# Five stacked graph layers with gated graph convolution and masked attention

A Trainium2 kernel in raw Bass, and a series of changes to it. Each change is traced through the code, then its result is given.

The kernel takes 3327 nodes as 26 blocks of 128 rows and walks each block in 7 column chunks of up to 512 (14 steps in layer 1, which passes over the chunks twice). SP loads and stores, PE transposes a chunk into a ring of `turn_ps` slots, ACT and DVE split it into `turned_hi` and `turned_lo`, and PE multiplies both into PSUM sums. The row buffers `row_in[k]` and `row[k]` alternate by block parity k. In layer 1 the attention weights of the next block are made in `row[k]` by a chain of `positive_part` (ACT), `add_right` (Pool), `exponential` (ACT) and `masked` (DVE) while the current block is multiplied. Order between engines, and between dependent instructions of one engine, comes from counting semaphores such as `turned`, `hi_done`, `raw_done`, `arg_done`, `exp_done` and `ready`.

## The inputs

The reference program's inputs, by name, type and shape:

~~~text
x: float32 [3327, 256]
adj: float32 [3327, 3327]
L1_gnn_W_sa: float32 [256, 256]
L1_gnn_a_sa: float32 [1, 512]
L1_gnn_W_gcnb: float32 [256, 256]
L1_gnn_b_gcnb: float32 [256]
L1_gnn_Wa: float32 [1, 512]
L1_gnn_ba: float32 [1]
L1_gnn_Wb: float32 [1, 512]
L1_gnn_bb: float32 [1]
L2_gnn_Wq: float32 [256, 256]
L2_gnn_bq: float32 [256]
L2_gnn_Wk: float32 [256, 256]
L2_gnn_bk: float32 [256]
L2_gnn_Wv: float32 [256, 256]
L2_gnn_bv: float32 [256]
L3_gnn_W_stack: float32 [2, 256, 512]
~~~

## The kernel

This version passes the check below. Parts that the changes do not touch are left out, as marked.

~~~python
from contextlib import ExitStack
import concourse.bass as bass
from concourse import mybir
P = 128
D = 256
DC = D // P
N = 3327
NB = -(-N // P)
NP = NB * P
CW = 512
NCH = -(-NP // CW)
GSTEPS = 2 * NCH
LN_EPS = 1e-5
SIGMOID_FROM = -87.0
LOW = -3.0e38
F32 = mybir.dt.float32
F32R = mybir.dt.float32r
ALU = mybir.AluOpType
ACT = mybir.ActivationFunctionType
AX = mybir.AxisListType
SCORES_AT = [(0, 1), (2, 3), (4,), (5,), (6,), (), ()]
ADJ_FIRST = 4
MASKS_POOL = 4
COUNTS_AT = [(4,), (5, 2), (6, 3), (), (), (), ()]
COUNTS_AT_2 = {5: 0, 6: 1}
assert [c for cs in SCORES_AT for c in cs] == list(range(NCH))
def width(c):
    return min(CW, NP - c * CW)
def live(c):
    return min(CW, N - c * CW)
def cols(c, w):
    return slice(c * CW, c * CW + w)
def wait_past(engine, semaphore, value):
    if isinstance(value, int) and value <= 0:
        return
    engine.wait_ge(semaphore, value)
def blocks(engine, slot):
    pairs = NB // 2
    for k in range(2):
        slot(0, k)
    with engine.Fori(1, pairs - 1) as half:
        for k in range(2):
            slot(half, k)
    for k in range(2):
        slot(pairs - 1, k)
PIECES = [0, 4, 13, 24, 26]
HALF_NB = NB // 2
def prep_blocks(engine, slot, tail=(), arrive=lambda piece: None):
    arrive(0)
    for b in range(4):
        slot(b // 2, b % 2, 0)
        for step in tail[b] if b < len(tail) else ():
            step()
    arrive(1)
    with engine.Fori(2, 6) as half:
        for k in range(2):
            slot(half, k, 0)
    slot(6, 0, 0)
    arrive(2)
    slot(6, 1, 1)
    with engine.Fori(7, 12) as half:
        for k in range(2):
            slot(half, k, 1)
    arrive(3)
    for k in range(2):
        slot(12, k, 1)
def following(half, k):
    return (half, 1) if k == 0 else (half + 1, 0)
def previous(half, k):
    return (half, 0) if k == 1 else (half - 1, 1)
def chunk_after(half, k, c, steps=NCH, by=1):
    if c + by < steps:
        return half, k, c + by
    return None if is_last(half, k) else (*following(half, k), c + by - steps)
# ... lines 75 to 81 left out
AHEAD = 2
TURNS = {(NCH, 2): lanes(2 * NCH, 2), (NCH, 3): lanes(2 * NCH, 3, (5, NCH + 5)),
         (GSTEPS, 3): lanes(2 * GSTEPS, 3, (2 * GSTEPS - 1,))}
def stream(half, k, c, steps=NCH, ring=2):
    lane, ago = TURNS[steps, ring]
    return steps * (2 * half + k) + c, lane[steps * k + c], ago[steps * k + c]
def is_last(half, k):
    return isinstance(half, int) and 2 * half + k == NB - 1
def graph_layers(nc, x, adj, eye, w_sa, a_sa, w_gcnb, b_gcnb, gate_w, gate_b, w_q, w_k, w_v, b_q, b_k,
                 b_v, w_stack, out):
    with ExitStack() as ctx:
        def sb(name, shape, dt=F32):
            return ctx.enter_context(nc.sbuf_tensor(name, shape, dt))
        def sem(name):
            return ctx.enter_context(nc.semaphore(name))
        def sems(name):
            return [sem(f"{name}{k}") for k in range(2)]
        ps = ctx.enter_context(nc.psum_tensor("ps", [P, 8, CW], F32))
# ... lines 100 to 104 left out
        def turned_h_ps(n):
            return ps[:, 6 if n < 2 else 7, 0:D]
# ... lines 107 to 151 left out
        def dram(name, shape):
            return nc.dram_tensor(name, shape, F32, kind="Internal").ap()
# ... lines 154 to 157 left out
        def st(k, a, w=1):
            return stat[k][:, a:a + w]
# ... lines 160 to 196 left out
        def alone(engine):
            engine.wait_ge(consts_in, 16)
        def wait_adj(engine, s, half, k, c):
            part_in = s["adj_in"] if c < ADJ_FIRST else s["adj_rest"]
            engine.wait_ge(part_in[k], 16 * (half + 1 + s["half0"]))
        @block.sync
        def _(sp):
            sp.dma_start(ident[:], eye).then_inc(consts_in, 16)
            def at(array, b):
                if isinstance(b, int):
                    return array[b]
                view = array[bass.ds(b, 1)]
                names = " ".join("cde"[:len(array.shape) - 2])
                return view.rearrange(f"o p {names} -> (o p) {names}")
            def load_adj(s, half, k, before=lambda part: None):
                b = 2 * half + k
                for part_of, (lo, hi) in enumerate(((0, ADJ_FIRST * CW), (ADJ_FIRST * CW, NP))):
                    before(part_of)
                    part_in = (s["adj_in"], s["adj_rest"])[part_of]
                    sp.dma_start(row_in[k][:, lo:hi], at(adj_rows, b)[:, lo:hi]).then_inc(part_in[k], 16)
            def load_piece(tiles, array, i, semaphore):
                sp.dma_start(tiles, array[PIECES[i]:PIECES[i + 1]].rearrange("b p c n -> p b c n"))\
                  .then_inc(semaphore[i], 16)
            def load_ht_piece(n, i):
                tile = i // 2
                lo, hi = (D * (PIECES[i + e] - tile * HALF_NB) for e in range(2))
                load_piece(row[tile][:, lo:hi].rearrange("p (b c n) -> p b c n", c=DC, n=P), ht_mid[n - 1], i,
                           phases[n]["ht_piece"])
            def load_h_piece(i):
                b0, b1 = PIECES[i], PIECES[i + 1]
                sp.dma_start(values[:, b0:b1, 1, :].bitcast(F32), h_mid[0][b0:b1].rearrange("b p d -> p b d"))\
                  .then_inc(phases[1]["h_piece"][i], 16)
            def layer_loads(n, base_from, ht_from, stores, freed_by, per, freed_after, extra_from=None,
                            next_weights=lambda: None):
                s = phases[n]
# ... lines 232 to 234 left out
                    def before(part_of):
                        sp.wait_ge(s[freed_by], per * (b - 2) + freed_after[part_of])
# ... lines 237 to 246 left out
                def store(half, k):
# ... lines 248 to 252 left out
                    for tile, array in stores:
                        sp.dma_start(at(array, b), tile[k][:]).then_inc(s["stored"][k], 16)
                def stored_until(b):
                    for k in range(2):
                        sp.wait_ge(s["stored"][k], 16 * len(stores) * ((b + 1 - k) // 2))
                if ht_from is not None:
                    sp.wait_ge(s["prep_mm"], NB)
                    for k in range(2):
                        load_ht(0, k)
                def slot(half, k):
# ... lines 263 to 268 left out
                    if final and k == 1 and n < 4:
                        next_weights()
                        sp.wait_ge(s["turned"], steps * (NB - 1))
                        stored_until(PIECES[2])
                        load_ht_piece(n + 1, 0)
# ... lines 274 to 287 left out
                if n < 4:
                    sp.wait_ge(s["turned"], steps * NB)
                    stored_until(PIECES[3])
                    load_ht_piece(n + 1, 2)
                if n == 0:
                    load_h_piece(2)
                store(NB // 2 - 1, 1)
                if n < 4:
                    stored_until(NB)
                    load_ht_piece(n + 1, 3)
                if n == 0:
                    load_h_piece(3)
            for i in range(2):
                of_i = slice(i * HALF_NB, (i + 1) * HALF_NB)
                sp.dma_start(h_0[i], x[of_i].rearrange("b p d -> p b d")).then_inc(phases[0]["x_in"][i], 16)
                load_adj(phases[0], 0, i)
            s = phases[1]
            rows_of = "(c p) n -> p c n"
            sp.dma_start(mix_cols, w_gcnb.rearrange(rows_of, p=P)).then_inc(s["wts_in"], 16)
            sp.dma_start(sa_cols[:, :, 0:D], w_sa.rearrange(rows_of, p=P)).then_inc(s["wts_in"], 16)
            sp.dma_start(a_left, a_sa[:, 0:D]).then_inc(s["wts_in"], 16)
            sp.dma_start(a_right, a_sa[:, D:2 * D]).then_inc(s["wts_in"], 16)
            sp.dma_start(bias_row[:], b_gcnb).then_inc(s["wts_in"], 16)
            sp.dma_start(gate_cols[:], gate_w).then_inc(s["wts_in"], 16)
            sp.dma_start(gate_bias[:], gate_b).then_inc(s["wts_in"], 16)
            sp.dma_start(bias_col[:, 0, :], b_q).then_inc(s["wts_in"], 16)
            sp.dma_start(bias_col[:, 1, :], b_k).then_inc(s["wts_in"], 16)
            by_chunk = (ADJ_FIRST, NCH)
            layer_loads(0, x, None, [(new_x, x_mid[0]), (new_h, h_mid[0]), (new_ht, ht_mid[0])],
                        "ready", NCH, by_chunk)
            def weights_2():
                sp.wait_ge(phases[1]["arg_done"], NCH * NB)
                s = phases[2]
                for i, w in ((1, w_k), (2, w_v)):
                    sp.dma_start(weights[:, :, i * D:(i + 1) * D], w.rearrange(rows_of, p=P)).then_inc(s["wts_in"], 16)
                sp.dma_start(value_bias, b_v).then_inc(s["wts_in"], 16)
            layer_loads(1, x_mid[0], ht_mid[0], [(new_x, x_mid[1]), (new_ht, ht_mid[1])],
                        "turned", GSTEPS, (GSTEPS, GSTEPS), next_weights=weights_2)
            sp.wait_ge(phases[1]["mix_mm"], NB)
            sp.dma_start(weights[:, :, 0:D], w_q.rearrange(rows_of, p=P)).then_inc(phases[2]["wq_in"], 16)
            def weights_3(n):
                def load():
                    sp.wait_ge(phases[n - 1]["query_mm"], NB)
                    sp.dma_start(weights[:, :, 0:2 * D], w_stack[n - 3].rearrange(rows_of, p=P))\
                      .then_inc(phases[n]["wts_in"], 16)
                return load
            layer_loads(2, x_mid[1], ht_mid[1], [(new_x, x_mid[2]), (new_h, h_mid[1]), (new_ht, ht_mid[2])],
                        "score_out", NCH, by_chunk, next_weights=weights_3(3))
            layer_loads(3, h_mid[1], ht_mid[2], [(new_x, h_mid[2]), (new_ht, ht_mid[3])],
                        "ready", NCH, by_chunk, next_weights=weights_3(4))
# ... lines 338 to 341 left out
        def _(pe):
            pe.wait_ge(consts_in, 16)
            def turn(s, src, g, c, source_ready):
# ... lines 345 to 347 left out
                for i in range(width(c) // P):
                    mm = pe.transpose(turn_ps[j][:, i * P:(i + 1) * P], src[:, c * CW + i * P:c * CW + (i + 1) * P],
                                      ident[:])
                mm.then_inc(s["turned"], 1)
            def multiply(s, bank, vals, g, c):
                value, j, _ = g
# ... lines 354 to 362 left out
            def turn_h(s, half, k):
                pe.wait_ge(s["h_done"], 2 * half + k + 1)
                src = new_x[k] if s["layer"] == 3 else new_h[k]
                for i in range(DC):
                    mm = pe.transpose(turned_h_ps(s["layer"])[:, i * P:(i + 1) * P], src[:, i * P:(i + 1) * P], ident[:])
                mm.then_inc(s["h_turned"], 1)
            s = phases[0]
            pe.wait_ge(s["prep_lo"], NB + s["block0"])
            def turn_row(s, half, k, c, ring=2):
                turn(s, row[k], stream(half, k, c, ring=ring), c,
                     lambda: pe.wait_ge(s["ready"], NCH * (2 * half + k) + c + 1))
            def layer0(half, k):
                b = 2 * half + k
                wait_past(pe, s["sums_read"], b - 1 + s["block0"])
                for c in range(NCH):
                    if after := chunk_after(half, k, c, by=AHEAD):
# ... lines 379 to 382 left out
            for c in range(AHEAD):
                turn_row(s, 0, 0, c, ring=3)
            blocks(pe, layer0)
            s = phases[1]
            pe.wait_ge(s["wts_set"], 1)
            def stage_wait(s, half, k):
                b = 2 * half + k
                pe.wait_ge(s["stage_set"], b + 1 + s["block1"])
                if isinstance(half, int) and b < 2:
                    if b == 1:
                        pe.wait_ge(s["sums_read"], s["block0"])
                    return
                pe.wait_ge(s["prep_lo"], b - 1 + s["block0"])
            def prep1(half, k, tile):
                stage_wait(s, half, k)
                for i in range(DC):
                    pe.matmul(prep_b_ps[k][:, 0:D + 1], ht_in[k][:, i, :], sa_cols[:, i, :], start=(i == 0),
                              stop=(i == DC - 1))
                for i in range(DC):
                    mm = pe.matmul(prep_a_ps[k][:, 0:P], right_cols[:, i, :], ht_in[k][:, i, :],
                                   start=(i == 0), stop=(i == DC - 1))
                mm.then_inc(s["prep_mm"], 1)
            prep_blocks(pe, prep1, [[], [], [lambda: turn_h(phases[0], *end)]])
            pe.wait_ge(s["prep_lo"], NB + s["block0"])
            def turn_step(half, k, g):
                if g < NCH:
# ... lines 409 to 413 left out
            def layer1(half, k):
                b = 2 * half + k
                wait_past(pe, s["sums_read"], b - 1 + s["block0"])
                for g in range(GSTEPS):
                    if after := chunk_after(half, k, g, GSTEPS, AHEAD):
                        turn_step(*after)
                    if g < NCH:
                        multiply(s, sum_ps[k], values, stream(half, k, g, GSTEPS, 3), g)
                    else:
                        multiply(s, score_ps[k], values2, stream(half, k, g, GSTEPS, 3), g - NCH)
                    if not (isinstance(half, int) and b == 0):
                        if g == 3:
                            turn_ts(*previous(half, k))
                        if g == 5:
                            mix(*previous(half, k))
                        if g == 13:
                            turn_h(s, *previous(half, k))
            def turn_ts(half, k):
                s = phases[1]
                wait_past(pe, s["h_out"], 2 * half + k)
                pe.wait_ge(s["ts_done"], 2 * half + k + 1)
                for i in range(DC):
                    mm = pe.transpose(small_ps[:, i * P:(i + 1) * P], side2[k][:, i * P:(i + 1) * P], ident[:])
                mm.then_inc(s["ts_turned"], 1)
            def mix(half, k):
                s = phases[1]
                pe.wait_ge(s["ts_out"], 2 * half + k + 1)
                pe.wait_ge(s["ht_in"][k], 16 * (half + 1 + s["half1"]))
# ... lines 442 to 454 left out
            for n in (2, 3, 4):
                s = phases[n]
                key_at = D
                value_at = 2 * D if n == 2 else 0
                pe.wait_ge(s["wts_in"], 16 * (3 if n == 2 else 1))
                def prep(half, k, tile):
                    stage_wait(s, half, k)
                    for o in range(DC):
                        for i in range(DC):
                            pe.matmul(prep_a_ps[k][:, o * P:(o + 1) * P],
                                      weights[:, i, key_at + o * P:key_at + (o + 1) * P], ht_in[k][:, i, :],
                                      start=(i == 0), stop=(i == DC - 1))
                    for i in range(DC):
                        mm = pe.matmul(prep_b_ps[k][:, 0:D], ht_in[k][:, i, :],
                                       weights[:, i, value_at:value_at + D], start=(i == 0), stop=(i == DC - 1))
                    mm.then_inc(s["prep_mm"], 1)
                last_turn = lambda: turn_h(phases[n - 1], *end)
                if n == 2:
# ... lines 473 to 475 left out
                prep_blocks(pe, prep, tail)
                pe.wait_ge(s["prep_lo"], NB + s["block0"])
                if n == 2:
                    pe.wait_ge(s["wq_in"], 16)
# ... lines 480 to 505 left out
                def attend(half, k):
                    b = 2 * half + k
                    wait_past(pe, s["sums_read"], b - 1 + s["block0"])
                    for c in range(NCH):
                        if not is_last(half, k):
# ... lines 511 to 521 left out
        def _(act):
            def hi_part(s, g, c):
                value, j, ago = g
                act.wait_ge(s["turned"], value + 1)
                wait_past(act, s["multiplied"], value - ago + 1)
                act.activation(turned_hi[j][:, 0:width(c)], turn_ps[j][:, 0:width(c)], ACT.Copy)\
                   .then_inc(s["hi_done"], 1)
            def side_copy(s, half, k):
                b = 2 * half + k
                steps = GSTEPS if s["layer"] == 1 else NCH
                act.wait_ge(s["multiplied"], steps * (b + 1))
                wait_past(act, s["sums_read"], b - 1 + s["block0"])
                if s["layer"] == 1:
                    act.activation(new_h[k][:], score_ps[k][:, D:2 * D], ACT.Copy)
                act.activation(side[k][:], sum_ps[k][:, D:2 * D], ACT.Copy).then_inc(s["side_done"], 1)
            def ht_copy(s, half, k):
                b = 2 * half + k
                act.wait_ge(s["h_turned"], b + 1)
                stores = {0: 3, 1: 2, 2: 3, 3: 2}[s["layer"]]
                wait_past(act, s["stored"][k], 16 * stores * half)
                act.activation(new_ht[k][:].rearrange("p c n -> p (c n)"), turned_h_ps(s["layer"]), ACT.Copy)\
                   .then_inc(s["h_out"], 1)
            s = phases[0]
            for i in range(2):
                of_i = slice(i * HALF_NB, (i + 1) * HALF_NB)
                act.wait_ge(s["prep_h"], i + 1)
                act.activation(values[:, of_i, 0, :], h_0[i], ACT.Relu).then_inc(s["prep_hi"], HALF_NB)
            def count(half, k, c):
                b = 2 * half + k
# ... lines 551 to 556 left out
                wait_adj(act, s, half, k, c)
                wait_past(act, s["turned"], NCH * (b - 2) + c + 1)
                act.activation(tile, row_in[k][:, cols(c, width(c))], ACT.Relu).then_inc(s["relu_done"], 1)
                act.wait_ge(s["relu_done"], (NCH - MASKS_POOL) * b + c - MASKS_POOL + 1)
                act.activation(tile, tile, ACT.Sign, accum_out=part[k][:, 0, c:c + 1])\
                   .then_inc(s["count_done"], 1)
            for a in range(NCH):
                count(0, 0, a)
            act.wait_ge(s["prep_lo"], NB)
            def layer0(half, k):
                b = 2 * half + k
# ... lines 568 to 587 left out
            s = phases[1]
            def prep1(half, k, tile):
                b = 2 * half + k
                act.activation(values[:, bass.ds(b, 1), 0, :].rearrange("p o d -> p (o d)"),
                               values[:, bass.ds(b, 1), 1, :].rearrange("p o d -> p (o d)").bitcast(F32), ACT.Copy)
                act.wait_ge(s["prep_mm"], b + 1)
                alone(act)
                act.activation(s_right[:, bass.ds(b * P, P)], prep_a_ps[k][:, 0:P], ACT.Copy)
                act.activation(values2[:, bass.ds(b, 1), 0, :].rearrange("p o d -> p (o d)"),
                               prep_b_ps[k][:, 0:D], ACT.Copy).then_inc(s["prep_hi"], 1)
            prep_blocks(act, prep1, [[], [], [lambda: ht_copy(phases[0], *end)]],
                        lambda i: act.wait_ge(s["h_piece"][i], 16))
            act.wait_ge(s["prep_lo"], NB + s["block0"])
            def positive_part(half, k, c):
                b = 2 * half + k
                if c == 0:
                    act.wait_ge(s["left_here"], b + 1)
                wait_past(act, s["turned"], GSTEPS * (b - 2) + NCH + c + 1)
                act.activation(row[k][:, cols(c, width(c))], s_right[:, cols(c, width(c))], ACT.Relu,
                               bias=st(k, 26), scale=99.0).then_inc(s["raw_done"], 1)
            def exponential(half, k, c):
                b = 2 * half + k
                act.wait_ge(s["arg_done"], NCH * b + c + 1)
                act.activation(row[k][:, cols(c, width(c))], row[k][:, cols(c, width(c))], ACT.Exp,
                               bias=st(k, 27), scale=-0.01).then_inc(s["exp_done"], 1)
            for c in range(NCH):
                positive_part(0, 0, c)
            for c in range(NCH):
                exponential(0, 0, c)
            def ts_copy(half, k):
                s = phases[1]
                act.wait_ge(s["ts_turned"], 2 * half + k + 1)
                act.activation(fold[k][:].rearrange("p c n -> p (c n)"), small_ps, ACT.Copy).then_inc(s["ts_out"], 1)
            def gate_exp(half, k):
                s = phases[1]
                act.wait_ge(s["gate_arg"], 2 * half + k + 1)
                act.activation(st(k, 2, 2), st(k, 0, 2), ACT.Exp, scale=-1.0).then_inc(s["gate_exp"], 1)
            def sig_tanh(half, k):
                s = phases[1]
                act.wait_ge(s["sig_arg"], 2 * half + k + 1)
                act.activation(side[k][:], side2[k][:], ACT.Tanh, scale=0.5).then_inc(s["sig_tanh"], 1)
            def layer1(half, k):
                b = 2 * half + k
                for g in range(GSTEPS):
                    if after := chunk_after(half, k, g, GSTEPS, AHEAD):
                        hi_part(s, stream(*after, GSTEPS, 3), after[2] % NCH)
                    if not is_last(half, k):
                        if g < NCH:
                            positive_part(*following(half, k), g)
                        else:
                            exponential(*following(half, k), g - NCH)
                    if not (isinstance(half, int) and b == 0):
                        prev = previous(half, k)
                        if g == 0:
                            side_copy(s, *prev)
                        if g == 3:
                            ts_copy(*prev)
                        if g == 6:
                            gate_exp(*prev)
                        if g == 9:
                            sig_tanh(*prev)
                        if g == 13:
                            ht_copy(s, *prev)
            for g in range(AHEAD):
                hi_part(s, stream(0, 0, g, GSTEPS, 3), g)
            blocks(act, layer1)
            side_copy(s, *end)
            for n in (2, 3, 4):
                s = phases[n]
                def prep(half, k, tile):
                    b = 2 * half + k
                    if n == 2:
                        act.wait_ge(s["prep_fold"], b + 1)
                        key_src, value_src = prep_fold[k]
                    else:
                        act.wait_ge(s["prep_mm"], b + 1)
                        key_src = prep_a_ps[k].rearrange("p (c n) -> p c n", c=DC)
                        value_src = prep_b_ps[k][:, 0:D]
                    alone(act)
                    act.activation(keys[:, :, 0, bass.ds(b * P, P)], key_src, ACT.Copy)
                    act.activation(values[:, bass.ds(b, 1), 0, :].rearrange("p o d -> p (o d)"), value_src,
                                   ACT.Copy).then_inc(s["prep_hi"], 1)
                last_copy = lambda: ht_copy(phases[n - 1], *end)
                if n == 2:
# ... lines 672 to 687 left out
                query_hi_part(0, 1)
                def exponential(half, k, c):
                    b = 2 * half + k
                    if c == 0:
                        act.wait_ge(s["top"], b + 1)
                    act.activation(row[k][:, cols(c, live(c))], row[k][:, cols(c, live(c))], ACT.Exp,
                                   bias=st(k, 1), accum_out=part[k][:, 1, c:c + 1])\
                       .then_inc(s["ready"] if n == 2 else s["exp_done"], 1)
                def attend(half, k):
                    b = 2 * half + k
# ... lines 698 to 717 left out
        def _(dve):
            nc.vector.memset(minus_half[:], -0.5).then_inc(consts_set, 1)
            nc.vector.memset(plus_half[:], 0.5).then_inc(consts_set, 1)
            def chained(semaphore, before):
                done = [0]
                def link(instruction):
                    done[0] += 1
                    instruction.then_inc(semaphore, 1)
                    dve.wait_ge(semaphore, before + done[0])
                return link
            def lo_part(s, g, c):
                value, j, ago = g
                dve.wait_ge(s["hi_done"], value + 1)
                wait_past(dve, s["multiplied"], value - ago + 1)
                dve.tensor_tensor(turned_lo[j][:, 0:width(c)], turn_ps[j][:, 0:width(c)],
                                  turned_hi[j][:, 0:width(c)].bitcast(F32), ALU.subtract).then_inc(s["lo_done"], 1)
            def take_wait(k, column):
                dve.memset(spare[k][:, column:column + 1], 0.0)
            def variance(link, src, k, semaphore):
                link(dve.bn_stats(st(k, 4, 6), src))
                take_wait(k, NCH)
                link(dve.bn_aggr(st(k, 10, 2), st(k, 4, 6)))
                dve.tensor_scalar(st(k, 12), st(k, 11), LN_EPS, None, ALU.add).then_inc(semaphore, 1)
            def relu_norm(link, src, k, rstd_ready, semaphore):
                rstd_ready()
                link(dve.tensor_scalar(new_h[k][:], src, st(k, 10), st(k, 13), ALU.subtract, ALU.mult))
                dve.tensor_scalar(new_h[k][:], new_h[k][:], 0.0, None, ALU.max).then_inc(semaphore, 1)
# ... lines 745 to 782 left out
            def degree_count(half, k):
                b = 2 * half + k
                dve.wait_ge(s["count_done"], NCH * (b + 1))
                dve.tensor_reduce(st(k, 14), part[k][:, 0, :], AX.X, ALU.add).then_inc(s["inverse"], 1)
            def inverse_norm(half, k):
                b = 2 * half + k
                link = chained(s["chain"], 2 * b)
                dve.wait_ge(s["root"], b + 1)
                link(dve.tensor_scalar(st(k, 16), st(k, 15), 1e-12, None, ALU.max))
                link(dve.reciprocal(st(k, 16), st(k, 16)))
            def incidence(half, k, c):
                w = width(c)
                dve.scalar_tensor_tensor(out=row[k][:, cols(c, w)], in0=row[k][:, cols(c, w)], scalar=st(k, 16),
                                         in1=row_in[k][:, cols(c, w)], op0=ALU.mult, op1=ALU.add,
                                         accum_out=part[k][:, 1, c:c + 1]).then_inc(s["ready"], 1)
            def epilogue0_sums(half, k):
# ... lines 799 to 801 left out
                link(dve.reciprocal(st(k, 18), st(k, 17)))
                dve.wait_ge(s["side_done"], b + 1 + s["block0"])
                wait_stores(s, 3, half, k)
                dve.tensor_tensor(new_x[k][:], sum_ps[k][:, 0:D], side[k][:], ALU.add).then_inc(s["sums_read"], 1)
            def epilogue0(half, k):
                b = 2 * half + k
                link = chained(s["chain2"], 6 * b + 2)
                dve.wait_ge(s["base_in"][k], 16 * (half + 1 + s["half0"]))
                dve.wait_ge(s["sums_read"], b + 1 + s["block0"])
                link(dve.scalar_tensor_tensor(out=new_x[k][:], in0=new_x[k][:], scalar=st(k, 18), in1=base[k][:],
                                              op0=ALU.mult, op1=ALU.add))
                variance(link, new_x[k][:], k, s["var"])
            def wait_stores(s, stores, half, k):
                wait_past(dve, s["stored"][k], 16 * stores * half)
            def epilogue_h(s, half, k, per):
                b = 2 * half + k
                link = chained(s["chain2"], per * b + per - 1)
                relu_norm(link, new_x[k][:], k, lambda: dve.wait_ge(s["rstd"], b + 1), s["h_done"])
# ... lines 820 to 846 left out
            s = phases[1]
            def prep1(half, k, tile):
                b = 2 * half + k
                dve.wait_ge(s["prep_hi"], b + 1 + s["block0"])
                dve.tensor_scalar(s_left[:, bass.ds(b, 1), 0], prep_b_ps[k][:, D:D + 1], 99.0, None, ALU.mult)
                dve.tensor_scalar(s_left[:, bass.ds(b, 1), 1], prep_b_ps[k][:, D:D + 1], -0.01, None, ALU.mult)
                dve.tensor_tensor(values[:, bass.ds(b, 1), 1, :].rearrange("p o d -> p (o d)"),
                                  values[:, bass.ds(b, 1), 1, :].rearrange("p o d -> p (o d)").bitcast(F32),
                                  values[:, bass.ds(b, 1), 0, :].rearrange("p o d -> p (o d)").bitcast(F32),
                                  ALU.subtract)
                dve.tensor_tensor(values2[:, bass.ds(b, 1), 1, :].rearrange("p o d -> p (o d)"),
                                  prep_b_ps[k][:, 0:D],
                                  values2[:, bass.ds(b, 1), 0, :].rearrange("p o d -> p (o d)").bitcast(F32),
                                  ALU.subtract).then_inc(s["prep_lo"], 1)
            prep_blocks(dve, prep1, [[lambda: epilogue_h(phases[0], *end, 6)]])
            def masked(half, k, c):
                b = 2 * half + k
                w = width(c)
                wait_adj(dve, s, half, k, c)
                dve.wait_ge(s["exp_done"], NCH * b + c + 1)
                dve.scalar_tensor_tensor(out=row[k][:, cols(c, w)], in0=row_in[k][:, cols(c, w)], scalar=0.0,
                                         in1=row[k][:, cols(c, w)], op0=ALU.not_equal, op1=ALU.mult,
                                         accum_out=part[k][:, 0, c:c + 1]).then_inc(s["ready"], 1)
            def left(half, k):
                dve.tensor_scalar(st(k, 26, 2), s_left[:, bass.ds(2 * half + k, 1), :]
                                  .rearrange("p o t -> p (o t)"), 1.0, None, ALU.mult).then_inc(s["left_here"], 1)
            dve.wait_ge(s["prep_lo"], NB + s["block0"])
            left(0, 0)
            for c in range(NCH):
                masked(0, 0, c)
            for g in range(AHEAD):
                lo_part(s, stream(0, 0, g, GSTEPS, 3), g)
            PER1 = 14
            def sums1(half, k):
                b = 2 * half + k
                link = chained(s["chain2"], PER1 * b)
                dve.wait_ge(s["side_done"], b + 1 + s["block0"])
                dve.tensor_tensor(side2[k][:], sum_ps[k][:, 0:D], side[k][:], ALU.add).then_inc(s["ts_done"], 1)
                wait_stores(s, 2, half, k)
                dve.tensor_tensor(new_x[k][:], score_ps[k][:, 0:D], new_h[k][:], ALU.add).then_inc(s["sums_read"], 1)
                link(dve.tensor_reduce(st(k, 14), part[k][:, 0, :], AX.X, ALU.add))
                link(dve.tensor_scalar(st(k, 15), st(k, 14), 1e-5, None, ALU.add))
                link(dve.reciprocal(st(k, 16), st(k, 15)))
            def gates1(half, k):
                s = phases[1]
                b = 2 * half + k
                dve.wait_ge(s["mix_mm"], b + 1)
                link = chained(s["chain2"], PER1 * b + 3)
                link(dve.tensor_tensor(st(k, 0, 2), mix_ps[:, D:D + 2], gate_bias[:], ALU.add))
                dve.tensor_scalar(st(k, 0, 2), st(k, 0, 2), SIGMOID_FROM, None, ALU.max).then_inc(s["gate_arg"], 1)
                link(dve.tensor_tensor(side2[k][:], mix_ps[:, 0:D], bias_row[:], ALU.add))
            def mixed1(half, k):
# ... lines 899 to 906 left out
                dve.scalar_tensor_tensor(out=side2[k][:], in0=new_x[k][:], scalar=st(k, 24), in1=side2[k][:],
                                         op0=ALU.mult, op1=ALU.add).then_inc(s["sig_arg"], 1)
            def result1(half, k):
                s = phases[1]
                b = 2 * half + k
                link = chained(s["chain2"], PER1 * b + 9)
                dve.wait_ge(s["sig_tanh"], b + 1)
                dve.wait_ge(s["base_in"][k], 16 * (half + 1 + s["half0"]))
                link(dve.tensor_scalar(new_x[k][:], side[k][:], 0.5, 0.5, ALU.mult, ALU.add))
                link(dve.tensor_tensor(new_x[k][:], new_x[k][:], base[k][:], ALU.add))
                variance(link, new_x[k][:], k, s["var"])
            def layer1(half, k):
                b = 2 * half + k
                if not is_last(half, k):
                    left(*following(half, k))
                for g in range(GSTEPS):
                    if g > NCH and not is_last(half, k):
                        masked(*following(half, k), g - NCH - 1)
                    if g == GSTEPS - 1 and not is_last(half, k):
                        masked(*following(half, k), NCH - 1)
                    if after := chunk_after(half, k, g, GSTEPS, AHEAD):
                        lo_part(s, stream(*after, GSTEPS, 3), after[2] % NCH)
                    if not (isinstance(half, int) and b == 0):
                        prev = previous(half, k)
                        if g == 1:
                            sums1(*prev)
                        if g == 6:
                            gates1(*prev)
                        if g == 7:
                            mixed1(*prev)
                        if g == 10:
                            result1(*prev)
                        if g == 12:
                            epilogue_h(s, *prev, PER1)
            blocks(dve, layer1)
            sums1(*end)
            for n in (2, 3, 4):
                s = phases[n]
                if n == 2:
                    dve.wait_ge(s["wts_in"], 3 * 16)
                def prep(half, k, tile):
                    b = 2 * half + k
                    if n == 2:
                        dve.wait_ge(s["prep_mm"], b + 1)
                        wait_past(dve, s["prep_hi"], b - 1 + s["block0"])
                        key_src, value_src = prep_fold[k]
                        dve.tensor_tensor(key_src, prep_a_ps[k].rearrange("p (c n) -> p c n", c=DC),
                                          bias_col[:, 1, :, None].broadcast_to((P, DC, P)), ALU.add)
                        dve.tensor_tensor(value_src, prep_b_ps[k][:, 0:D], value_bias, ALU.add)\
                           .then_inc(s["prep_fold"], 1)
                    else:
                        key_src = prep_a_ps[k].rearrange("p (c n) -> p c n", c=DC)
                        value_src = prep_b_ps[k][:, 0:D]
                    dve.wait_ge(s["prep_hi"], b + 1 + s["block0"])
                    dve.tensor_tensor(keys[:, :, 1, bass.ds(b * P, P)], key_src,
                                      keys[:, :, 0, bass.ds(b * P, P)].bitcast(F32), ALU.subtract)
                    dve.tensor_tensor(values[:, bass.ds(b, 1), 1, :].rearrange("p o d -> p (o d)"), value_src,
                                      values[:, bass.ds(b, 1), 0, :].rearrange("p o d -> p (o d)").bitcast(F32),
                                      ALU.subtract).then_inc(s["prep_lo"], 1)
                if n == 2:
                    tail = [[lambda: gates1(*end)], [lambda: mixed1(*end)], [lambda: result1(*end)],
                            [lambda: epilogue_h(phases[1], *end, PER1)]]
                elif n == 3:
                    tail = [[lambda: epilogue_h(phases[2], *end, 6)]]
                else:
                    tail = []
                prep_blocks(dve, prep, tail)
                for k in range(2):
                    dve.memset(row[k][:, N:NP], 0.0)
                def query_fold_part(half, k):
                    b = 2 * half + k
                    dve.wait_ge(s["query_mm"], b + 1)
                    dve.tensor_tensor(fold[k][:], small_ps.rearrange("p (c n) -> p c n", c=DC),
                                      bias_col[:, 0, :, None].broadcast_to((P, DC, P)), ALU.add)\
                       .then_inc(s["query_fold"], 1)
                def query_lo_part(half, k):
                    b = 2 * half + k
                    dve.wait_ge(s["query_hi"], b + 1)
                    if n == 2:
# ... lines 986 to 991 left out
                def score_out(half, k, c):
# ... lines 993 to 995 left out
                    dve.wait_ge(s["score_mm"], NCH * b + c + 1)
                    wait_past(dve, s["turned"], NCH * (b - 2) + c + 1)
                    top = part[k][:, 0, c:c + 1]
                    if n == 2:
# ... lines 1000 to 1007 left out
                def row_top(half, k):
                    b = 2 * half + k
                    dve.wait_ge(s["score_out"], NCH * (b + 1))
                    link = chained(s["chain"], b)
                    link(dve.tensor_reduce(st(k, 0), part[k][:, 0, :], AX.X, ALU.max))
                    dve.tensor_scalar(st(k, 1), st(k, 0), -1.0, None, ALU.mult).then_inc(s["top"], 1)
                def weigh(half, k, c):
                    b = 2 * half + k
# ... lines 1016 to 1032 left out
                def epilogue(half, k):
# ... lines 1034 to 1036 left out
                    link(dve.reciprocal(st(k, 18), st(k, 17)))
                    dve.wait_ge(s["side_done"], b + 1 + s["block0"])
                    dve.wait_ge(s["base_in"][k], 16 * (half + 1 + s["half0"]))
                    if n < 4:
# ... lines 1041 to 1043 left out
                    dve.tensor_tensor(new_x[k][:], sum_ps[k][:, 0:D], side[k][:], ALU.add)\
                       .then_inc(s["sums_read"], 1)
                    dve.wait_ge(s["sums_read"], b + 1 + s["block0"])
                    link(dve.scalar_tensor_tensor(out=new_x[k][:], in0=new_x[k][:], scalar=st(k, 18),
                                                  in1=base[k][:], op0=ALU.mult, op1=ALU.add))
# ... lines 1049 to 1057 left out
                    dve.wait_ge(s["extra_in"][k], 16 * (half + 1))
                    dve.tensor_tensor(new_x[k][:], new_x[k][:], side2[k][:], ALU.add).then_inc(s["h_out"], 1)
                def attend(half, k):
                    b = 2 * half + k
# ... lines 1062 to 1087 left out
            def rstd(arg, done):
                def slot(half, k):
                    pool.wait_ge(arg, 2 * half + k + 1)
                    nc.gpsimd.tensor_tensor(st(k, 13), st(k, 12), minus_half[:, 0:1], ALU.pow).then_inc(done, 1)
                return slot
# ... lines 1093 to 1106 left out
            def piece_here(n):
                return lambda i: pool.wait_ge(phases[n]["ht_piece"][i], 16 * n)
# ... lines 1109 to 1122 left out
            def root(half, k):
                pool.wait_ge(s["inverse"], 2 * half + k + 1)
                nc.gpsimd.tensor_tensor(st(k, 15), st(k, 14), plus_half[:], ALU.pow).then_inc(s["root"], 1)
# ... lines 1126 to 1146 left out
            def layer1(half, k):
                if not is_last(half, k):
                    add_right(*following(half, k))
                if not (isinstance(half, int) and 2 * half + k == 0):
                    norm1(*previous(half, k))
# ... lines 1152 to 1155 left out
            def layer2(half, k):
                if not is_last(half, k):
                    norm2(half, k)
# ... lines 1159 to 1161 left out
def kernel(x, adj, L1_gnn_W_sa, L1_gnn_a_sa, L1_gnn_W_gcnb, L1_gnn_b_gcnb, L1_gnn_Wa, L1_gnn_ba, L1_gnn_Wb,
# ... lines 1163 to 1167 left out
    def plain(a):
        return np.ascontiguousarray(np.asarray(a))
# ... lines 1170 to 1176 left out
    def on_all(a):
        return plain(np.tile(plain(a).reshape(1, -1), (P, 1)))
    def by_feature(a):
        return plain(plain(a).reshape(-1, P).T)
# ... lines 1181 to 1198 left out
    args = [nc.dram_tensor(name, a.shape, mybir.dt.from_np(a.dtype), kind="ExternalInput").ap()
            for name, a in arrays.items()]
    out = nc.dram_tensor("out", (NB, P, D), F32, kind="ExternalOutput").ap()
# ... lines 1202 to 1205 left out
~~~

## The check

Each version is built for the chip and then run in the instruction-level simulator with its race detector on. The run must end, and the outputs must be finite and agree with the reference within bounds. A version can fail by a data race (a PSUM bank conflict among them), a semaphore race, a deadlock, NaN or inf, wrong values, a read of memory that it has not written, or a refusal by the build. The simulator fills memory that was never written with NaN and refuses most reads of bytes that still belong to an earlier tile.

## Change 1, to the kernel above

~~~diff
--- before.py
+++ after.py
@@ -300,6 +300,7 @@
             for i in range(2):
                 of_i = slice(i * HALF_NB, (i + 1) * HALF_NB)
                 sp.dma_start(h_0[i], x[of_i].rearrange("b p d -> p b d")).then_inc(phases[0]["x_in"][i], 16)
+            for i in range(2):
                 load_adj(phases[0], 0, i)
             s = phases[1]
             rows_of = "(c p) n -> p c n"
@@ -322,7 +323,7 @@
                     sp.dma_start(weights[:, :, i * D:(i + 1) * D], w.rearrange(rows_of, p=P)).then_inc(s["wts_in"], 16)
                 sp.dma_start(value_bias, b_v).then_inc(s["wts_in"], 16)
             layer_loads(1, x_mid[0], ht_mid[0], [(new_x, x_mid[1]), (new_ht, ht_mid[1])],
-                        "turned", GSTEPS, (GSTEPS, GSTEPS), next_weights=weights_2)
+                        "turned", GSTEPS, by_chunk, next_weights=weights_2)
             sp.wait_ge(phases[1]["mix_mm"], NB)
             sp.dma_start(weights[:, :, 0:D], w_q.rearrange(rows_of, p=P)).then_inc(phases[2]["wq_in"], 16)
             def weights_3(n):
@@ -631,6 +632,10 @@
                 for g in range(GSTEPS):
                     if after := chunk_after(half, k, g, GSTEPS, AHEAD):
                         hi_part(s, stream(*after, GSTEPS, 3), after[2] % NCH)
+                    if isinstance(half, int) and b == 0:
+                        for c in (2 * g, 2 * g + 1):
+                            if c < NCH:
+                                exponential(0, 0, c)
                     if not is_last(half, k):
                         if g < NCH:
                             positive_part(*following(half, k), g)
@@ -642,9 +647,9 @@
                             side_copy(s, *prev)
                         if g == 3:
                             ts_copy(*prev)
-                        if g == 6:
+                        if g == 5:
                             gate_exp(*prev)
-                        if g == 9:
+                        if g == 7:
                             sig_tanh(*prev)
                         if g == 13:
                             ht_copy(s, *prev)
@@ -944,16 +949,21 @@
                 s = phases[n]
                 if n == 2:
                     dve.wait_ge(s["wts_in"], 3 * 16)
-                def prep(half, k, tile):
+                def prep_with_bias(half, k, tile):
+                    b = 2 * half + k
+                    dve.wait_ge(s["prep_mm"], b + 1)
+                    wait_past(dve, s["prep_hi"], b - 1 + s["block0"])
+                    key_src, value_src = prep_fold[k]
+                    dve.tensor_tensor(key_src, prep_a_ps[k].rearrange("p (c n) -> p c n", c=DC),
+                                      bias_col[:, 1, :, None].broadcast_to((P, DC, P)), ALU.add)
+                    dve.tensor_tensor(value_src, prep_b_ps[k][:, 0:D], value_bias, ALU.add)\
+                       .then_inc(s["prep_fold"], 1)
+                    if not (isinstance(half, int) and b == 0):
+                        prep_lo_parts(*previous(half, k))
+                def prep_lo_parts(half, k, tile=None):
                     b = 2 * half + k
                     if n == 2:
-                        dve.wait_ge(s["prep_mm"], b + 1)
-                        wait_past(dve, s["prep_hi"], b - 1 + s["block0"])
                         key_src, value_src = prep_fold[k]
-                        dve.tensor_tensor(key_src, prep_a_ps[k].rearrange("p (c n) -> p c n", c=DC),
-                                          bias_col[:, 1, :, None].broadcast_to((P, DC, P)), ALU.add)
-                        dve.tensor_tensor(value_src, prep_b_ps[k][:, 0:D], value_bias, ALU.add)\
-                           .then_inc(s["prep_fold"], 1)
                     else:
                         key_src = prep_a_ps[k].rearrange("p (c n) -> p c n", c=DC)
                         value_src = prep_b_ps[k][:, 0:D]
@@ -970,7 +980,9 @@
                     tail = [[lambda: epilogue_h(phases[2], *end, 6)]]
                 else:
                     tail = []
-                prep_blocks(dve, prep, tail)
+                prep_blocks(dve, prep_with_bias if n == 2 else prep_lo_parts, tail)
+                if n == 2:
+                    prep_lo_parts(*end)
                 for k in range(2):
                     dve.memset(row[k][:, N:NP], 0.0)
                 def query_fold_part(half, k):
~~~

The change regroups the first loads, frees row_in by chunk in layer 1, adds exponential(0, 0, c) calls inside layer1, moves gate_exp and sig_tanh earlier, and delays layer 2's prep_lo_parts by one block. Two things are to be checked: whether gate_arg can reach gate_exp's value without ACT's later hi_part calls, and whether each row[0] chunk is exponentiated exactly once before masked reads it.

On ACT, step 5 of `layer1` now issues `hi_part` for step 7 (`AHEAD = 2`) and then `gate_exp`, which waits for `gate_arg`. DVE raises `gate_arg` in `gates1` at `if g == 6:`, behind `lo_part` of step 8. In block 1 that `lo_part` has value 14 + 8 = 22 and waits for `hi_done` 23. The 23rd `hi_part` stands in ACT's step 6, behind `gate_exp`, so only 22 can have run. ACT waits for DVE and DVE for ACT: a closed circle, but one that starts in block 1, since `gate_exp` is skipped where b is 0.

Block 0 comes first. The `exponential(0, 0, c)` loop ahead of `layer1` stays, and steps 0 to 3 apply Exp to chunks 0 to 6 of `row[0]` again. `masked(0, 0, 0)` waits for `exp_done` 1, supplied by the first pass, and rewrites chunk 0 in place.

The second Exp waits only for `arg_done` 1, long reached. ACT has waited for `left_here` but not for `ready`, and `left(0, 0)` precedes `masked`. At step 0 the repeated Exp reads chunk 0 of `row[0]` unordered against DVE's write, a data race.

Verdict: it fails with a data race.

Result: the version failed with a data race.

~~~text
RaceCondition: Single-core race (core 0)
READ(row0) without proper synchronization with prior op WRITE(row0) which is DVE instruction #903, but this READ is only synchronized with DVE instructions through #902.
Prior Instruction I-9922 : DVE TensorScalarPtr wait:S[exp_done_1]>=1 out=[dt.float32@row0_set:[[3328, 128], [1, 512]], dt.float32@part0_set:[[14, 128], [1, 1]]] in=[dt.float32@row_in0_set:[[3328, 128], [1, 512]], 0, dt.float32@row0_set:[[3328, 128], [1, 512]]] op0=AluOpType.not_equal reverse0=False op1=AluOpType.mult reverse1=False apply_transpose=False is_tensor_scalar_addr=False is_scalar_tensor_tensor=True is_tensor_tensor_scan=False negate_second_output=False  update:S[ready_1]++1
[cut]
~~~

## Change 2, to the kernel above

~~~diff
--- before.py
+++ after.py
@@ -300,6 +300,7 @@
             for i in range(2):
                 of_i = slice(i * HALF_NB, (i + 1) * HALF_NB)
                 sp.dma_start(h_0[i], x[of_i].rearrange("b p d -> p b d")).then_inc(phases[0]["x_in"][i], 16)
+            for i in range(2):
                 load_adj(phases[0], 0, i)
             s = phases[1]
             rows_of = "(c p) n -> p c n"
@@ -392,7 +393,10 @@
                     if b == 1:
                         pe.wait_ge(s["sums_read"], s["block0"])
                     return
-                pe.wait_ge(s["prep_lo"], b - 1 + s["block0"])
+                if s["layer"] == 2:
+                    pe.wait_ge(s["prep_fold"], b - 1)
+                else:
+                    pe.wait_ge(s["prep_lo"], b - 1 + s["block0"])
             def prep1(half, k, tile):
                 stage_wait(s, half, k)
                 for i in range(DC):
@@ -610,10 +614,6 @@
                 act.wait_ge(s["arg_done"], NCH * b + c + 1)
                 act.activation(row[k][:, cols(c, width(c))], row[k][:, cols(c, width(c))], ACT.Exp,
                                bias=st(k, 27), scale=-0.01).then_inc(s["exp_done"], 1)
-            for c in range(NCH):
-                positive_part(0, 0, c)
-            for c in range(NCH):
-                exponential(0, 0, c)
             def ts_copy(half, k):
                 s = phases[1]
                 act.wait_ge(s["ts_turned"], 2 * half + k + 1)
@@ -631,6 +631,13 @@
                 for g in range(GSTEPS):
                     if after := chunk_after(half, k, g, GSTEPS, AHEAD):
                         hi_part(s, stream(*after, GSTEPS, 3), after[2] % NCH)
+                    if isinstance(half, int) and b == 0:
+                        for c in (2 * g, 2 * g + 1):
+                            if c < NCH:
+                                positive_part(0, 0, c)
+                        for c in (2 * g - 6, 2 * g - 5):
+                            if 0 <= c < NCH:
+                                exponential(0, 0, c)
                     if not is_last(half, k):
                         if g < NCH:
                             positive_part(*following(half, k), g)
@@ -872,8 +879,6 @@
                                   .rearrange("p o t -> p (o t)"), 1.0, None, ALU.mult).then_inc(s["left_here"], 1)
             dve.wait_ge(s["prep_lo"], NB + s["block0"])
             left(0, 0)
-            for c in range(NCH):
-                masked(0, 0, c)
             for g in range(AHEAD):
                 lo_part(s, stream(0, 0, g, GSTEPS, 3), g)
             PER1 = 14
@@ -920,6 +925,10 @@
                 if not is_last(half, k):
                     left(*following(half, k))
                 for g in range(GSTEPS):
+                    if isinstance(half, int) and b == 0:
+                        for c in (2 * g - 8, 2 * g - 7):
+                            if 0 <= c < NCH:
+                                masked(0, 0, c)
                     if g > NCH and not is_last(half, k):
                         masked(*following(half, k), g - NCH - 1)
                     if g == GSTEPS - 1 and not is_last(half, k):
@@ -944,16 +953,21 @@
                 s = phases[n]
                 if n == 2:
                     dve.wait_ge(s["wts_in"], 3 * 16)
-                def prep(half, k, tile):
+                def prep_with_bias(half, k, tile):
+                    b = 2 * half + k
+                    dve.wait_ge(s["prep_mm"], b + 1)
+                    wait_past(dve, s["prep_hi"], b - 1 + s["block0"])
+                    key_src, value_src = prep_fold[k]
+                    dve.tensor_tensor(key_src, prep_a_ps[k].rearrange("p (c n) -> p c n", c=DC),
+                                      bias_col[:, 1, :, None].broadcast_to((P, DC, P)), ALU.add)
+                    dve.tensor_tensor(value_src, prep_b_ps[k][:, 0:D], value_bias, ALU.add)\
+                       .then_inc(s["prep_fold"], 1)
+                    if not (isinstance(half, int) and b == 0):
+                        prep_lo_parts(*previous(half, k))
+                def prep_lo_parts(half, k, tile=None):
                     b = 2 * half + k
                     if n == 2:
-                        dve.wait_ge(s["prep_mm"], b + 1)
-                        wait_past(dve, s["prep_hi"], b - 1 + s["block0"])
                         key_src, value_src = prep_fold[k]
-                        dve.tensor_tensor(key_src, prep_a_ps[k].rearrange("p (c n) -> p c n", c=DC),
-                                          bias_col[:, 1, :, None].broadcast_to((P, DC, P)), ALU.add)
-                        dve.tensor_tensor(value_src, prep_b_ps[k][:, 0:D], value_bias, ALU.add)\
-                           .then_inc(s["prep_fold"], 1)
                     else:
                         key_src = prep_a_ps[k].rearrange("p (c n) -> p c n", c=DC)
                         value_src = prep_b_ps[k][:, 0:D]
@@ -970,7 +984,9 @@
                     tail = [[lambda: epilogue_h(phases[2], *end, 6)]]
                 else:
                     tail = []
-                prep_blocks(dve, prep, tail)
+                prep_blocks(dve, prep_with_bias if n == 2 else prep_lo_parts, tail)
+                if n == 2:
+                    prep_lo_parts(*end)
                 for k in range(2):
                     dve.memset(row[k][:, N:NP], 0.0)
                 def query_fold_part(half, k):
~~~

The change issues both x loads first, interleaves block 0's positive_part, exponential and masked with layer1's steps, and in layer 2 delays prep_lo_parts a block and makes stage_wait use prep_fold. Two things are to be checked: whether raw_done's count identifies the chunks that positive_part has written in row, and whether prep_fold covers every read of prep_a_ps and prep_b_ps before their reuse.

`positive_part` raises `raw_done` by 1 per chunk, whatever the block. In the version it starts from, increments 1 to 7 are chunks 0 to 6 of `row[0]`. Now step 0 writes chunks 0 and 1 of `row[0]`, then `positive_part(*following(half, k), g)` writes chunk 0 of `row[1]`; step 1 writes chunks 2 and 3 of `row[0]`, then chunk 1 of `row[1]`. Increment 3 belongs to `row[1]`, and the first seven cover only chunks 0 to 4 of `row[0]`.

Pool's `add_right` works block by block between this Relu and `exponential`, which counts `arg_done` as `NCH * b + c + 1`. The diff leaves Pool alone, so count 3 still stands for chunk 2 of `row[0]`. Pool can update that chunk before ACT's Relu writes it in step 1. That Relu waits for nothing of Pool's: its `turned` bound is 14 * -2 + 10 = -18. The two writes of `row[0]` race.

In layer 2 only the two adds of `prep_with_bias` read `prep_a_ps[k]` and `prep_b_ps[k]`, and the second raises `prep_fold`. A count of b - 1 includes block b - 2, the previous user, so that place holds.

Verdict: it fails with a data race.

Result: the version failed with a data race.

~~~text
RaceCondition: Single-core race (core 0)
WRITE(row0) without proper synchronization with prior op WRITE(row0) which is Pool instruction #322, but this WRITE is only synchronized with Pool instructions through #319.
Prior Instruction I-13489 :  PL TensorTensor wait:S[raw_done_1]>=3 out=[dt.float32@row0_set+1024:[[3328, 128], [1, 512]]] in=[dt.float32@row0_set+1024:[[3328, 128], [1, 512]], dt.float32@s_right_set+1024:[[3328, 128], [1, 512]]] op=AluOpType.add  update:S[arg_done_1]++1
Current Instruction I-7222 : ACT Activation out=[dt.float32@row0_set+1024:[[3328, 128], [1, 512]]] in=[dt.float32@s_right_set+1024:[[3328, 128], [1, 512]], dt.float32@stat0_set+26:[[40, 128], [1, 1]], 99, 0] func=ActivationFunctionType.Relu  update:S[raw_done_1]++1
~~~

## Change 3, to the kernel above

~~~diff
--- before.py
+++ after.py
@@ -631,6 +631,10 @@
                 for g in range(GSTEPS):
                     if after := chunk_after(half, k, g, GSTEPS, AHEAD):
                         hi_part(s, stream(*after, GSTEPS, 3), after[2] % NCH)
+                    if isinstance(half, int) and b == 0:
+                        for c in (2 * g, 2 * g + 1):
+                            if c < NCH:
+                                exponential(0, 0, c)
                     if not is_last(half, k):
                         if g < NCH:
                             positive_part(*following(half, k), g)
@@ -642,9 +646,9 @@
                             side_copy(s, *prev)
                         if g == 3:
                             ts_copy(*prev)
-                        if g == 6:
+                        if g == 5:
                             gate_exp(*prev)
-                        if g == 9:
+                        if g == 7:
                             sig_tanh(*prev)
                         if g == 13:
                             ht_copy(s, *prev)
~~~

The change adds calls of exponential(0, 0, c) to the first block of ACT's layer1 and moves gate_exp from step 6 to 5 and sig_tanh from step 9 to 7. Two things are to be checked: whether each chunk of row[0] is exponentiated exactly once before masked reads it, and whether gate_arg can reach gate_exp's value without any hi_part that ACT issues after it.

Ahead of `layer1`, ACT still runs `exponential(0, 0, c)` for all seven chunks. The new calls repeat it in block 0: chunks 0 and 1 at step 0, up to chunk 6 at step 3. `masked(0, 0, 0)` on DVE waits for `exp_done` 1, which the first pass gives, then multiplies chunk 0 of `row[0]` in place and raises `ready`. The second Exp waits only for `arg_done` 1, already reached. ACT has waited for `left_here` 1, but `left(0, 0)` stands before `masked` on DVE, and no ACT line here waits for `ready`. So at step 0 the repeated Exp reads chunk 0 of `row[0]` with nothing ordering it after DVE's write: a data race. It would also put Exp over masked weights and count `exp_done` twice.

At step 5 `gate_exp` follows `hi_part` of step 7. `gates1`, which raises `gate_arg`, stands in DVE's step 6 behind `lo_part` of step 8. In block 1 that `lo_part` waits for `hi_done` 14 + 8 + 1 = 23, and the 23rd `hi_part` is in ACT's step 6, behind `gate_exp`. This second fault is a deadlock, but `gate_exp` is skipped in block 0, where the race already occurs.

Verdict: it fails with a data race.

Result: the version failed with a data race.

~~~text
RaceCondition: Single-core race (core 0)
READ(row0) without proper synchronization with prior op WRITE(row0) which is DVE instruction #903, but this READ is only synchronized with DVE instructions through #902.
Prior Instruction I-9918 : DVE TensorScalarPtr wait:S[exp_done_1]>=1 out=[dt.float32@row0_set:[[3328, 128], [1, 512]], dt.float32@part0_set:[[14, 128], [1, 1]]] in=[dt.float32@row_in0_set:[[3328, 128], [1, 512]], 0, dt.float32@row0_set:[[3328, 128], [1, 512]]] op0=AluOpType.not_equal reverse0=False op1=AluOpType.mult reverse1=False apply_transpose=False is_tensor_scalar_addr=False is_scalar_tensor_tensor=True is_tensor_tensor_scan=False negate_second_output=False  update:S[ready_1]++1
[cut]
~~~

## Change 4, to the kernel above

~~~diff
--- before.py
+++ after.py
@@ -322,7 +322,7 @@
                     sp.dma_start(weights[:, :, i * D:(i + 1) * D], w.rearrange(rows_of, p=P)).then_inc(s["wts_in"], 16)
                 sp.dma_start(value_bias, b_v).then_inc(s["wts_in"], 16)
             layer_loads(1, x_mid[0], ht_mid[0], [(new_x, x_mid[1]), (new_ht, ht_mid[1])],
-                        "turned", GSTEPS, (GSTEPS, GSTEPS), next_weights=weights_2)
+                        "turned", GSTEPS, by_chunk, next_weights=weights_2)
             sp.wait_ge(phases[1]["mix_mm"], NB)
             sp.dma_start(weights[:, :, 0:D], w_q.rearrange(rows_of, p=P)).then_inc(phases[2]["wq_in"], 16)
             def weights_3(n):
~~~

The change lets layer 1's adjacency loads refill the two parts of row_in[k] after ADJ_FIRST and NCH steps of turned, where both waited for GSTEPS. Two things are to be checked: whether masked has finished reading each part of row_in[k] when turned reaches its new value, and whether the first NCH steps of turn_step include every transpose that reads row_in[k], in column order.

DVE issues `masked` for block b inside block b - 1: chunks 0 to 5 at steps 8 to 13, chunk 6 also at step 13, each ahead of that step's `lo_part`. For block 0 all seven precede the first `lo_part`. Block b's `lo_part` of step 0 comes at step 12, behind chunk 4. Part 0, chunks 0 to 3, now waits for steps 0 to 3: four transposes in a ring of three `turn_ps` slots, so one rewrites a slot that a `lo_part` of block b has read. The Trainium skill's PSUM page makes VectorE's queue strict FIFO, so those `masked` reads are over. Part 1 waits for seven steps; steps 3 to 6 likewise need a `lo_part` of step 3 or later, issued in block b behind chunk 6.

`positive_part` takes chunk c of `row[k]` as free at step count `NCH + c + 1`, and steps from 7 on multiply `values2`, the projected features that attention weighs. Steps 0 to 6 multiply `values` by the adjacency in `row_in[k]`, chunk g at step g. Counts 4 and 7 match `ADJ_FIRST` and `NCH`, so each refill follows its part's last reader.

Verdict: it passes the check.

Result: the version passed the check.

## Change 5, to the kernel above

~~~diff
--- before.py
+++ after.py
@@ -300,6 +300,7 @@
             for i in range(2):
                 of_i = slice(i * HALF_NB, (i + 1) * HALF_NB)
                 sp.dma_start(h_0[i], x[of_i].rearrange("b p d -> p b d")).then_inc(phases[0]["x_in"][i], 16)
+            for i in range(2):
                 load_adj(phases[0], 0, i)
             s = phases[1]
             rows_of = "(c p) n -> p c n"
@@ -392,7 +393,10 @@
                     if b == 1:
                         pe.wait_ge(s["sums_read"], s["block0"])
                     return
-                pe.wait_ge(s["prep_lo"], b - 1 + s["block0"])
+                if s["layer"] == 2:
+                    pe.wait_ge(s["prep_fold"], b - 1)
+                else:
+                    pe.wait_ge(s["prep_lo"], b - 1 + s["block0"])
             def prep1(half, k, tile):
                 stage_wait(s, half, k)
                 for i in range(DC):
@@ -610,10 +614,6 @@
                 act.wait_ge(s["arg_done"], NCH * b + c + 1)
                 act.activation(row[k][:, cols(c, width(c))], row[k][:, cols(c, width(c))], ACT.Exp,
                                bias=st(k, 27), scale=-0.01).then_inc(s["exp_done"], 1)
-            for c in range(NCH):
-                positive_part(0, 0, c)
-            for c in range(NCH):
-                exponential(0, 0, c)
             def ts_copy(half, k):
                 s = phases[1]
                 act.wait_ge(s["ts_turned"], 2 * half + k + 1)
@@ -631,6 +631,13 @@
                 for g in range(GSTEPS):
                     if after := chunk_after(half, k, g, GSTEPS, AHEAD):
                         hi_part(s, stream(*after, GSTEPS, 3), after[2] % NCH)
+                    if isinstance(half, int) and b == 0:
+                        for c in (2 * g, 2 * g + 1):
+                            if c < NCH:
+                                positive_part(0, 0, c)
+                        for c in (2 * g - 6, 2 * g - 5):
+                            if 0 <= c < NCH:
+                                exponential(0, 0, c)
                     if not is_last(half, k):
                         if g < NCH:
                             positive_part(*following(half, k), g)
@@ -650,6 +657,8 @@
                             ht_copy(s, *prev)
             for g in range(AHEAD):
                 hi_part(s, stream(0, 0, g, GSTEPS, 3), g)
+            for c in range(NCH):
+                positive_part(0, 0, c)
             blocks(act, layer1)
             side_copy(s, *end)
             for n in (2, 3, 4):
@@ -872,8 +881,6 @@
                                   .rearrange("p o t -> p (o t)"), 1.0, None, ALU.mult).then_inc(s["left_here"], 1)
             dve.wait_ge(s["prep_lo"], NB + s["block0"])
             left(0, 0)
-            for c in range(NCH):
-                masked(0, 0, c)
             for g in range(AHEAD):
                 lo_part(s, stream(0, 0, g, GSTEPS, 3), g)
             PER1 = 14
@@ -920,6 +927,10 @@
                 if not is_last(half, k):
                     left(*following(half, k))
                 for g in range(GSTEPS):
+                    if isinstance(half, int) and b == 0:
+                        for c in (2 * g - 8, 2 * g - 7):
+                            if 0 <= c < NCH:
+                                masked(0, 0, c)
                     if g > NCH and not is_last(half, k):
                         masked(*following(half, k), g - NCH - 1)
                     if g == GSTEPS - 1 and not is_last(half, k):
@@ -944,16 +955,21 @@
                 s = phases[n]
                 if n == 2:
                     dve.wait_ge(s["wts_in"], 3 * 16)
-                def prep(half, k, tile):
+                def prep_with_bias(half, k, tile):
+                    b = 2 * half + k
+                    dve.wait_ge(s["prep_mm"], b + 1)
+                    wait_past(dve, s["prep_hi"], b - 1 + s["block0"])
+                    key_src, value_src = prep_fold[k]
+                    dve.tensor_tensor(key_src, prep_a_ps[k].rearrange("p (c n) -> p c n", c=DC),
+                                      bias_col[:, 1, :, None].broadcast_to((P, DC, P)), ALU.add)
+                    dve.tensor_tensor(value_src, prep_b_ps[k][:, 0:D], value_bias, ALU.add)\
+                       .then_inc(s["prep_fold"], 1)
+                    if not (isinstance(half, int) and b == 0):
+                        prep_lo_parts(*previous(half, k))
+                def prep_lo_parts(half, k, tile=None):
                     b = 2 * half + k
                     if n == 2:
-                        dve.wait_ge(s["prep_mm"], b + 1)
-                        wait_past(dve, s["prep_hi"], b - 1 + s["block0"])
                         key_src, value_src = prep_fold[k]
-                        dve.tensor_tensor(key_src, prep_a_ps[k].rearrange("p (c n) -> p c n", c=DC),
-                                          bias_col[:, 1, :, None].broadcast_to((P, DC, P)), ALU.add)
-                        dve.tensor_tensor(value_src, prep_b_ps[k][:, 0:D], value_bias, ALU.add)\
-                           .then_inc(s["prep_fold"], 1)
                     else:
                         key_src = prep_a_ps[k].rearrange("p (c n) -> p c n", c=DC)
                         value_src = prep_b_ps[k][:, 0:D]
@@ -970,7 +986,9 @@
                     tail = [[lambda: epilogue_h(phases[2], *end, 6)]]
                 else:
                     tail = []
-                prep_blocks(dve, prep, tail)
+                prep_blocks(dve, prep_with_bias if n == 2 else prep_lo_parts, tail)
+                if n == 2:
+                    prep_lo_parts(*end)
                 for k in range(2):
                     dve.memset(row[k][:, N:NP], 0.0)
                 def query_fold_part(half, k):
~~~

The change issues both x loads first, calls positive_part(0, 0, c) ahead of and inside layer1, interleaves block 0's exponential and masked there, and in layer 2 delays prep_lo_parts and makes stage_wait use prep_fold. Two things are to be checked: whether prep_fold covers every read of prep_a_ps and prep_b_ps before reuse, and whether positive_part writes each row[0] chunk once, as raw_done's waiters count.

In layer 2 the two adds of `prep_with_bias` read `prep_a_ps[k]` and `prep_b_ps[k]`; ACT's `prep` and `prep_lo_parts` read the copy `prep_fold[k]` instead. The second add raises `prep_fold`. `stage_wait` of block b asks for b - 1 counts, which include block b - 2, the previous user of the same k. That wait covers the reuse.

`positive_part(0, 0, c)` now stands in a loop ahead of `blocks(act, layer1)` and again in block 0's steps 0 to 3. The first pass writes all seven chunks of `row[0]`. Step 0 then issues one `hi_part` and the Relu of chunk 0 again. That call waits for `left_here` 1, already met, and its `turned` bound is 14 * -2 + 8 = -20, which `wait_past` skips. Nothing between the two waits for `raw_done`, and issue order is not completion, so two ACT writes of `row[0]` chunk 0 race.

The pair alone writes equal values, but the second also lands unordered against Pool's `add_right`. It is `raw_done` increment 8 too, formerly `row[1]` chunk 0; that miscount can act only after this write.

Verdict: it fails with a data race.

Result: the version failed with a data race.

~~~text
RaceCondition: Single-core race (core 0)
WRITE(row0) without proper synchronization with prior op WRITE(row0) which is Activation instruction #577, but this WRITE is only synchronized with Activation instructions through #574.
Prior Instruction I-7213 : ACT Activation wait:S[left_here_1]>=1 out=[dt.float32@row0_set:[[3328, 128], [1, 512]]] in=[dt.float32@s_right_set:[[3328, 128], [1, 512]], dt.float32@stat0_set+26:[[40, 128], [1, 1]], 99, 0] func=ActivationFunctionType.Relu  update:S[raw_done_1]++1
Current Instruction I-7223 : ACT Activation wait:S[left_here_1]>=1 out=[dt.float32@row0_set:[[3328, 128], [1, 512]]] in=[dt.float32@s_right_set:[[3328, 128], [1, 512]], dt.float32@stat0_set+26:[[40, 128], [1, 1]], 99, 0] func=ActivationFunctionType.Relu  update:S[raw_done_1]++1
~~~
